# A change to a kernel

A Trainium2 kernel in Tile for eight cores. Each change is traced through the code before it is run; then its result is given, and at the end why.

## The inputs

From the reference program:

~~~python
kernel_name = 'mk_xattn_ffn_d1_seqx_r4_dd884b'
~~~

The reference program's inputs, by name, type and shape, before any split over the cores:

~~~text
x: bfloat16 [16, 100, 256]
ctx_1024: bfloat16 [16, 361, 256]
mask_Bx1x1xS2_ff1: bfloat16 [16, 1, 1, 361]
L0_xattn_wq: bfloat16 [256, 256]
L0_xattn_bq: bfloat16 [256]
L0_xattn_wk: bfloat16 [256, 256]
L0_xattn_bk: bfloat16 [256]
L0_xattn_wv: bfloat16 [256, 256]
L0_xattn_bv: bfloat16 [256]
L0_xattn_wo: bfloat16 [256, 256]
L0_xattn_bo: bfloat16 [256]
L0_ffn_norm_g: bfloat16 [256]
L0_ffn_norm_b: bfloat16 [256]
L0_ffn_slot_g: bfloat16 [256]
L0_ffn_slot_b: bfloat16 [256]
L0_ffn_scale: bfloat16 [1]
L0_ffn_slot_embeds: bfloat16 [16, 64, 256]
L0_ffn_Wg: bfloat16 [16, 256, 512]
L0_ffn_bg: bfloat16 [16, 512]
L0_ffn_Wu: bfloat16 [16, 256, 512]
L0_ffn_bu: bfloat16 [16, 512]
L0_ffn_Wd: bfloat16 [16, 512, 256]
L0_ffn_bd: bfloat16 [16, 256]
~~~

## The kernel

This version passes the check below.

~~~python
from concourse import mybir, bass
from concourse.masks import make_identity
from concourse.libnrt import (
    PhysicalAddress,
    get_dma_mask_from_physical,
    logical_to_physical_core_id,
)
BF = mybir.dt.bfloat16
F32 = mybir.dt.float32
I32 = mybir.dt.int32
ACT = mybir.ActivationFunctionType
ALU = mybir.AluOpType
AX = mybir.AxisListType
ENG = mybir.EngineType
CORES = ("core_a", "core_b", "hbm")
def input_shard_spec():
    return {
        "x": (CORES, None, None),
        "ctx_1024": (CORES, None, None),
        "mask_Bx1x1xS2_ff1": (CORES, None, None, None),
        "L0_ffn_slot_embeds": (CORES, None, None),
    }
B, N, D, S2, H, HD = 2, 100, 256, 361, 16, 16
E, SL, F = 16, 64, 512
KT = [(0, 128), (128, 128), (256, 105)]
EPS = 1e-5
LIM = 280.0
NW = 14
def kernel(tc, ins, outs):
    nc = tc.nc
    out = outs[0]
    x, ctx, mask = ins["x"], ins["ctx_1024"], ins["mask_Bx1x1xS2_ff1"]
    g = lambda n: ins["L0_" + n]
    with tc.sbuf_pool(name="cst", bufs=1) as cp, tc.sbuf_pool(name="rot", bufs=2) as rp:
        ident = cp.tile([128, 128], BF, name="ident")
        ones = cp.tile([128, 128], BF, name="ones")
        ones_row = ones[0:1, :]
        nhalf = cp.tile([128, 2], F32, name="nhalf")
        warm = cp.tile([1, 2], F32, name="warm")
        mrow = cp.tile([B, 384], BF, name="mrow")
        msel = cp.tile([B, B, N], BF, name="msel")
        x_sb = cp.tile([N, B, D], BF, name="x_sb")
        ctx_sb = cp.tile([128, B, 3, D], BF, name="ctx_sb")
        w_sb = {nm: cp.tile([128, 2, D], BF, name=nm + "_sb") for nm in ("wk", "wq", "wv", "wo")}
        se_sb = cp.tile([128, 1, D], BF, name="se_sb")
        rows = cp.tile([1, 2, D], BF, name="rows")
        vrow = cp.tile([10, 128], BF, name="vrow")
        sc_row = cp.tile([1, 1], BF, name="sc_row")
        brow = cp.tile([128, 128], BF, name="brow")
        row = lambda nm: g(nm)[:].rearrange("(o d) -> o d", o=1)
        def ld_w(nm):
            nc.sync.dma_start(out=w_sb[nm][:], in_=g("xattn_" + nm)[:, :].rearrange("(k p) d -> p k d", p=128))
        def ld_ctx(b):
            nc.sync.dma_start(out=ctx_sb[:, b, 0:2, :], in_=ctx[b, 0:256, :].rearrange("(t p) d -> p t d", p=128))
        ctx_ms = tc.manual_schedule(engines={ENG.PE, ENG.Activation, ENG.DVE, ENG.Pool, ENG.SP})
        ctx_ms.__enter__()
        make_identity(nc, ident[:])
        nc.vector.memset(ones[:], 1.0)
        nc.vector.memset(nhalf[:], -0.5)
        nc.vector.memset(mrow[:, S2:], 0.0)
        nc.sync.dma_start(out=x_sb[:], in_=x[:, :, :].rearrange("b n d -> n b d"))
        ld_ctx(0)
        nc.scalar.dma_start(out=ctx_sb[0:105, 0, 2, :], in_=ctx[0, 256:361, :])
        nc.scalar.activation(out=warm[:], in_=nhalf[0:1, 0:2], func=ACT.Exp)
        ld_w("wk")
        nc.gpsimd.dma_start(out=rows[:, 0, :], in_=row("xattn_bq"))
        nc.gpsimd.dma_start(out=mrow[:, 0:S2], in_=mask[:, 0, 0, :])
        ld_w("wq")
        ld_ctx(1)
        nc.sync.dma_start(out=ctx_sb[0:105, 1, 2, :], in_=ctx[1, 256:361, :])
        nc.sync.dma_start(out=se_sb[:, 0, :], in_=g("ffn_slot_embeds")[:, :, :].rearrange("e s d -> (e s) d"))
        ld_w("wv")
        ld_w("wo")
        vr = lambda i, nm: nc.gpsimd.dma_start(out=vrow[2 * i:2 * i + 2, :], in_=g(nm)[:].rearrange("(k p) -> k p", p=128))
        vr(0, "ffn_slot_g")
        vr(1, "ffn_slot_b")
        nc.gpsimd.dma_start(out=sc_row[:], in_=g("ffn_scale")[:].rearrange("(o d) -> o d", o=1))
        bo_row = cp.tile([1, D], BF, name="bo_row")
        def ld_late():
            vr(4, "xattn_bv")
            nc.gpsimd.dma_start(out=bo_row[:], in_=row("xattn_bo"))
            vr(2, "ffn_norm_g")
            vr(3, "ffn_norm_b")
            nc.gpsimd.memset(vaug[:, :, :, :, HD:HD + 1], 1.0)
            nc.gpsimd.dma_start(out=brow[0:64, :], in_=g("ffn_bg")[:, :].rearrange("e (c p) -> (e c) p", p=128))
            nc.gpsimd.dma_start(out=brow[64:128, :], in_=g("ffn_bu")[:, :].rearrange("e (c p) -> (e c) p", p=128))
            nc.gpsimd.dma_start(out=bd_sb[:], in_=g("ffn_bd")[:, :])
        bd_sb = cp.tile([16, D], BF, name="bd_sb")
        wg_sb, wu_sb, wd_sb = [], [], []
        def ld_experts():
            for e in range(E):
                t1 = cp.tile([128, 2, F], BF, tag="wg", bufs=NW, name="wg")
                t2 = cp.tile([128, 2, F], BF, tag="wu", bufs=NW, name="wu")
                t3 = cp.tile([128, 4, D], BF, tag="wd", bufs=NW, name="wd")
                if e == 0:
                    nc.gpsimd.memset(t1[:, 0, 0:1], 0.0)
                nc.sync.dma_start(out=t1[:], in_=g("ffn_Wg")[e].rearrange("(k p) f -> p k f", p=128))
                nc.sync.dma_start(out=t2[:], in_=g("ffn_Wu")[e].rearrange("(k p) f -> p k f", p=128))
                nc.sync.dma_start(out=t3[:], in_=g("ffn_Wd")[e].rearrange("(c p) o -> p c o", p=128))
                wg_sb.append(t1); wu_sb.append(t2); wd_sb.append(t3)
        hsel = cp.tile([128, 8], BF, name="hsel")
        hmask = cp.tile([128, 4], BF, name="hmask")
        xn = cp.tile([N, B, D], BF, name="xn")
        x1 = cp.tile([N, B, D], F32, name="x1")
        xnT = cp.tile([128, 2, B * N], BF, name="xnT")
        vcol = cp.tile([128, 10], F32, name="vcol")
        bvc = cp.tile([128, 2], BF, name="bvc")
        bcol = cp.tile([128, 128], F32, name="bcol")
        mb = cp.tile([128, B, 3], F32, name="mb")
        mbs = cp.tile([128, B, 3], F32, name="mbs")
        maxm = cp.tile([B, 1], F32, name="maxm")
        ctxT = cp.tile([128, B, 2, S2], BF, name="ctxT")
        KTt = cp.tile([128, B, 2, S2], BF, name="KTt")
        qbd = cp.tile([128, 2, B, 4, N], BF, name="qbd")
        vaug = cp.tile([128, B, 3, H, HD + 1], BF, name="vaug")
        se1 = cp.tile([128, 2, 128], BF, name="se1")
        seT = cp.tile([128, 8, 2, 128], BF, name="seT")
        PT = [cp.tile([128, 3, H * N], BF, name=f"pt{b}") for b in range(B)]
        on = cp.tile([N, B, D], BF, name="on")
        ot = cp.tile([128, B, 2, N], BF, name="ot")
        xn2 = cp.tile([N, B, D], BF, name="xn2")
        xhT = cp.tile([128, B, 2, N], BF, name="xhT")
        Ebn = cp.tile([N, B, E * SL], BF, name="Ebn")
        esum = cp.tile([N, B, E], BF, name="esum")
        esT = cp.tile([E, B, N], BF, name="esT")
        rs_ = cp.tile([N, B], F32, name="rs_")
        ET = cp.tile([128, B, 8, N], BF, name="ET")
        sT = cp.tile([128, 2, E, 128], BF, name="sT")
        every = cp.tile([N, 8, B * D], BF, name="every")
        def ln_stats_a(src, n, eps_a, eps_b, tag):
            P = src.shape[0]
            st = rp.tile([128, 2, 6], F32, name="st_" + tag, bufs=1)
            mv = rp.tile([128, 2, 2], F32, name="mv_" + tag, bufs=1)
            vv = rp.tile([128, 2], F32, name="vv_" + tag, bufs=1)
            for i in range(n):
                nc.vector.bn_stats(out=st[:P, i, :], in_=src[:, i, :])
                nc.vector.bn_aggr(out=mv[:P, i, :], in_=st[:P, i, :])
            nc.vector.tensor_scalar(out=vv[:P, :n], in0=mv[:P, :n, 1], scalar1=eps_a, scalar2=eps_b, op0=ALU.mult, op1=ALU.add)
            return mv, vv
        def ln_stats_b(vv, P, n, tag):
            rs = rp.tile([128, 2], F32, name="rs_" + tag, bufs=1)
            nc.gpsimd.tensor_tensor(out=rs[:P, :n], in0=vv[:P, :n], in1=nhalf[:P, :n], op=ALU.pow)
            return rs
        def ln_stats(src, n, eps_a, eps_b, tag):
            mv, vv = ln_stats_a(src, n, eps_a, eps_b, tag)
            return mv, ln_stats_b(vv, src.shape[0], n, tag)
        def ln_apply(eng, dst, src, mv, rs, i, P):
            eng.tensor_scalar(out=dst, in0=src, scalar1=mv[:P, i, 0:1], scalar2=rs[:P, i:i + 1], op0=ALU.subtract, op1=ALU.mult)
        sg = lambda k: vcol[:, 0 + k:1 + k]
        sb_ = lambda k: vcol[:, 2 + k:3 + k]
        ng = lambda k: vcol[:, 4 + k:5 + k]
        nb = lambda k: vcol[:, 6 + k:7 + k]
        class Gate:
            def __init__(self, b, p0, p1, accum=True):
                self.b, self.p0, self.n, self.accum = b, p0, p1 - p0, accum
            def logits(self, m):
                self.lt = lt = m[:, 0:self.n * N].rearrange("p (t n) -> p t n", t=self.n)
                for t in range(self.n):
                    for k in range(2):
                        nc.tensor.matmul(lt[:, t, :], seT[:, self.p0 + t, k, :], xhT[:, self.b, k, :], start=t == 0 and k == 0, stop=True, skip_group_check=True)
            def top(self):
                self.nmx = rp.tile([128, 4], BF, name="nmx", bufs=4)
                nc.vector.tensor_reduce(out=self.nmx[:, 0:self.n], in_=self.lt, axis=AX.X, op=ALU.max, negate=True)
            def shift(self):
                n = self.n
                nc.tensor.matmul(self.lt, ident[:], self.nmx[:, 0:n].rearrange("p (t o) -> p t o", o=1).broadcast_to([128, n, N]),
                                 start=False, stop=True, skip_group_check=True)
                self.DT = rp.tile([128, 4, N], BF, name="DT", bufs=5)
                self.cs = rp.tile([128, 4], F32, name="cs", bufs=5)
            def exp(self, t=None):
                if self.accum:
                    for t in range(self.n) if t is None else (t,):
                        nc.scalar.activation(out=self.DT[:, t, :], in_=self.lt[:, t, :], func=ACT.Exp, accum_out=self.cs[:, t:t + 1])
                else:
                    nc.scalar.activation(out=self.DT[:, 0:self.n, :], in_=self.lt, func=ACT.Exp)
            def norm(self):
                n = self.n
                DT, cs = self.DT[:, 0:n, :], self.cs[:, 0:n]
                if not self.accum:
                    nc.vector.tensor_reduce(out=cs, in_=DT, axis=AX.X, op=ALU.add)
                nc.vector.reciprocal(cs, cs)
                nc.vector.tensor_tensor(out=DT, in0=DT, in1=cs.rearrange("p (t o) -> p t o", o=1).broadcast_to([128, n, N]), op=ALU.mult)
            def flip(self, m, cpy):
                for t in range(self.n):
                    nc.tensor.transpose(m[:N, t * 128:(t + 1) * 128], self.DT[:, t, :], ident[:])
                self.Dn = rp.tile([N, 512], BF, name="Dn", bufs=5)
                cpy(self.Dn[:, 0:self.n * 128], m[:N, 0:self.n * 128])
            def slots(self, m, k, eng):
                b, w = self.b, self.n * 128
                nc.tensor.matmul(m[:, 0:w], xn2[:, b, k * 128:(k + 1) * 128], self.Dn[:, 0:w], start=True, stop=True)
                dst = sT[:, k, 2 * self.p0:2 * self.p0 + 2 * self.n, b * SL:(b + 1) * SL]
                src = m[:, 0:w].rearrange("p (e s) -> p e s", s=SL)
                if eng is nc.scalar:
                    nc.scalar.activation(out=dst, in_=src, func=ACT.Identity, bias=nb(k), scale=ng(k))
                else:
                    nc.vector.tensor_scalar(out=dst, in0=src, scalar1=ng(k), scalar2=nb(k), op0=ALU.mult, op1=ALU.add)
        class Combine:
            def __init__(self, b):
                self.b = b
                self.rmm = rp.tile([N, 1], F32, name="rmm")
            def logits(self, m):
                self.m = m
                for hf in range(2):
                    for k in range(2):
                        nc.tensor.matmul(m[:N, hf, :], xhT[:, self.b, k, :], seT[:, hf * 4:hf * 4 + 4, k, :], start=k == 0, stop=k == 1)
            def top(self):
                nc.vector.tensor_reduce(out=self.rmm[:], in_=self.m[:N, :, :], axis=AX.XY, op=ALU.max, negate=True)
            def exp(self):
                nc.scalar.activation(out=Ebn[:, self.b, :].rearrange("p (h c) -> p h c", h=2), in_=self.m[:N, :, :], func=ACT.Exp,
                                     bias=self.rmm[:], accum_out=rs_[:, self.b:self.b + 1])
            def flip(self, m, cpy):
                for p in range(8):
                    nc.tensor.transpose(m[:, p * N:(p + 1) * N], Ebn[:, self.b, p * 128:(p + 1) * 128], ident[:N, :N])
                cpy(ET[:, self.b, :, :], m[:, 0:8 * N].rearrange("p (e n) -> p e n", e=8))
            def expert_sums(self, hf):
                with nc.allow_low_precision("weights of the output bias"):
                    nc.vector.tensor_reduce(out=esum[:, self.b, hf * 8:hf * 8 + 8], in_=Ebn[:, self.b, hf * 512:(hf + 1) * 512].rearrange("p (e s) -> p e s", e=8), axis=AX.X, op=ALU.add)
        vcopy = lambda o, i: nc.vector.tensor_copy(o, i)
        acopy = lambda o, i: nc.scalar.copy(o, i)
        def av(b, o, hs):
            pt = PT[b]
            for h in hs:
                w = N if h % 8 == 7 else 128
                for t, (k0, kn) in enumerate(KT):
                    nc.tensor.matmul(o[:w, h * 17:(h + 1) * 17], pt[:kn, t, h * N:h * N + w], vaug[:kn, b, t, h, :], start=t == 0, stop=t == 2)
        def av_out(b, o):
            ov = o[:N, 0:H * 17].rearrange("p (h c) -> p h c", h=H)
            rz = rp.tile([N, H], F32, name="rz")
            nc.vector.reciprocal(rz[:], ov[:, :, 16])
            nc.vector.tensor_tensor(out=on[:, b, :].rearrange("p (h c) -> p h c", h=H), in0=ov[:, :, 0:HD],
                                    in1=rz[:].rearrange("p (h o) -> p h o", o=1).broadcast_to([N, H, HD]), op=ALU.mult)
        def wo_flip(b, m, cpy):
            mo = m[:].rearrange("p (k c) -> p k c", k=2)
            for k in range(2):
                nc.tensor.transpose(mo[:, k, 0:N], on[:, b, k * 128:(k + 1) * 128], ident[:N, :N])
            cpy(ot[:, b, :, :], mo[:, :, 0:N])
        def wo_mm(b, m):
            nc.tensor.matmul(m[:N, 0:D], ones_row[:, 0:N], rows[:, 1, :], start=True, stop=False)
            for k in range(2):
                nc.tensor.matmul(m[:N, 0:D], ot[:, b, k, :], w_sb["wo"][:, k, :], start=False, stop=k == 1)
            nc.vector.tensor_tensor(out=x1[:, b, :], in0=m[:N, 0:D], in1=x_sb[:, b, :], op=ALU.add)
        def ln2_stats(b):
            return ln_stats(x1[:, b:b + 1, :], 1, 1.0 + EPS, EPS * EPS, f"x1{b}")
        def ln2_apply(b, st):
            mv, rs = st
            ln_apply(nc.vector, xn2[:, b, :], x1[:, b, :], mv, rs, 0, N)
        def ln2_flip(b, m):
            for k in range(2):
                nc.tensor.transpose(m[:, k * 128:k * 128 + N], xn2[:, b, k * 128:(k + 1) * 128], ident[:N, :N])
            for k in range(2):
                nc.scalar.activation(out=xhT[:, b, k, :], in_=m[:, k * 128:k * 128 + N], func=ACT.Identity, bias=nb(k), scale=ng(k))
        with tc.psum_pool(name="psA", bufs=1) as pp:
            def m_tile(dt=F32):
                return pp.tile([128, 512] if dt == F32 else [128, 1024], dt, tag="m", bufs=4, name="m")
            def s_tile():
                return pp.tile([128, 2, 512], F32, tag="s", bufs=2, name="s")
            def ctx_flip(b):
                ms = [m_tile(BF), m_tile(BF)]
                for k in range(2):
                    for t, (k0, kn) in enumerate(KT):
                        nc.tensor.transpose(ms[k][:, k0:k0 + kn], ctx_sb[:kn, b, t, k * 128:(k + 1) * 128], ident[:kn, :kn])
                return ms
            def ctx_copy(b, ms, cpy):
                for k in range(2):
                    cpy[k](ctxT[:, b, k, :], ms[k][:, 0:S2])
            qmx = cp.tile([128, 2, B], F32, name="qmx")
            kmx = cp.tile([128, 2, B], F32, name="kmx")
            flag = [cp.tile([1, 1], I32, name=f"flag{b}") for b in range(B)]
            def k_mm(b, ms):
                for k in range(2):
                    for gg in range(2):
                        nc.tensor.matmul(ms[gg][:, 0:S2], w_sb["wk"][:, k, gg * 128:(gg + 1) * 128], ctxT[:, b, k, :], start=k == 0, stop=k == 1)
            def k_max(b, ms, gg):
                nc.vector.tensor_reduce(out=kmx[:, gg, b:b + 1], in_=ms[gg][:, 0:S2], axis=AX.X, op=ALU.max, apply_absolute_value=True)
            def k_out(b, ms, gg, cpy):
                cpy(KTt[:, b, gg, :], ms[gg][:, 0:S2])
            def q_mm(gg, m):
                for k in range(2):
                    nc.tensor.matmul(m[:, 0:B * N], w_sb["wq"][:, k, gg * 128:(gg + 1) * 128], xnT[:, k, :], start=k == 0, stop=False)
                nc.tensor.matmul(m[:, 0:B * N], rows[:, 0, gg * 128:(gg + 1) * 128], ones_row[:, 0:1].broadcast_to([1, B * N]), start=False, stop=True)
            def q_max(m, gg):
                nc.vector.tensor_reduce(out=qmx[:, gg, :], in_=m[:, 0:B * N].rearrange("p (b q) -> p b q", b=B), axis=AX.X, op=ALU.max, apply_absolute_value=True)
            qsb = cp.tile([128, 2, N], BF, name="qsb")
            def q_out(src, gg, b):
                nc.vector.tensor_tensor(
                    out=qbd[:, gg, b, :, :],
                    in0=src.rearrange("p (o q) -> p o q", o=1).broadcast_to([128, 4, N]),
                    in1=hmask[:].rearrange("p (j o) -> p j o", o=1).broadcast_to([128, 4, N]), op=ALU.mult)
            def guard_a(b):
                pr = rp.tile([128, 2, 8], BF, name="pr")
                kq = rp.tile([128, 2], F32, name="kq")
                nc.vector.tensor_tensor(out=kq[:], in0=kmx[:, :, b], in1=qmx[:, :, b], op=ALU.mult)
                nc.vector.tensor_tensor(out=pr[:], in0=hsel[:].rearrange("p (o h) -> p o h", o=1).broadcast_to([128, 2, 8]),
                                        in1=kq[:].rearrange("p (g o) -> p g o", o=1).broadcast_to([128, 2, 8]), op=ALU.mult)
                m = m_tile()
                nc.tensor.matmul(m[:, 0:16], ones[:], pr[:].rearrange("p g h -> p (g h)"), start=True, stop=True)
                return m
            def guard_b(b, m):
                bd = rp.tile([128, 1], F32, name="bd")
                nc.vector.tensor_reduce(out=bd[:], in_=m[:, 0:16], axis=AX.X, op=ALU.max)
                fl = rp.tile([128, 1], F32, name="fl")
                nc.vector.tensor_scalar(out=fl[:], in0=bd[:], scalar1=LIM, scalar2=-1e30, op0=ALU.is_gt, op1=ALU.mult)
                nc.vector.tensor_scalar(out=mbs[:, b, :], in0=mb[:, b, :], scalar1=fl[:], scalar2=None, op0=ALU.add)
                nc.vector.tensor_scalar(out=flag[b][:], in0=bd[0:1, :], scalar1=LIM, scalar2=None, op0=ALU.is_gt)
            def v_mm(b, t):
                k0, kn = KT[t]
                m = m_tile()
                for k in range(2):
                    nc.tensor.matmul(m[:kn, 0:D], ctxT[:, b, k, k0:k0 + kn], w_sb["wv"][:, k, :], start=k == 0, stop=k == 1)
                return m
            def v_proj(b, t, cpy):
                v_out(b, t, v_mm(b, t), cpy)
            def v_out(b, t, m, cpy):
                kn = KT[t][1]
                cpy(vaug[:kn, b, t, :, 0:HD], m[:kn, 0:D].rearrange("p (h c) -> p h c", h=H))
            S = {}
            def score(b, i):
                gg, t = i // 3, i % 3
                k0, kn = KT[t]
                s = S[b, i] = s_tile()
                for r in range(2):
                    nc.tensor.matmul(s[:kn, r, 0:4 * N], KTt[64 * r:64 * r + 64, b, gg, k0:k0 + kn],
                                     qbd[64 * r:64 * r + 64, gg, b, :, :], start=True, stop=True)
            def exp(b, i):
                gg, t = i // 3, i % 3
                kn = KT[t][1]
                nc.scalar.activation(
                    out=PT[b][:kn, t, gg * 8 * N:(gg + 1) * 8 * N].rearrange("p (r c) -> p r c", r=2),
                    in_=S.pop((b, i))[:kn, :, 0:4 * N], func=ACT.Exp, bias=mbs[:kn, b, t:t + 1], scale=0.25)
            def fallback(b):
                pt = PT[b]
                fv = nc.values_load(flag[b][0:1, 0:1], engines=[ENG.PE, ENG.Activation, ENG.DVE], skip_runtime_bounds_check_because="only compared with zero")
                with tc.If(fv != 0):
                    nm = rp.tile([N, H], BF, name="nm", bufs=1)
                    for h in range(H):
                        m = m_tile()
                        gg, r, j = h // 8, (h // 4) % 2, h % 4
                        nc.tensor.matmul(m[:N, 0:S2], qbd[64 * r:64 * r + 64, gg, b, j, :], KTt[64 * r:64 * r + 64, b, gg, :], start=True, stop=False)
                        nc.tensor.matmul(m[:N, 0:S2], msel[:, b, :], mrow[:, 0:S2], start=False, stop=True)
                        nc.vector.tensor_reduce(out=nm[:, h:h + 1], in_=m[:N, 0:S2], axis=AX.X, op=ALU.max, negate=True)
                    for gg in range(2):
                        dg = rp.tile([N, 8, N], BF, name="dg", bufs=1)
                        nc.vector.tensor_tensor(out=dg[:], in0=ident[:N, 0:N].rearrange("p (o q) -> p o q", o=1).broadcast_to([N, 8, N]),
                                                in1=nm[:, gg * 8:gg * 8 + 8].rearrange("p (h o) -> p h o", o=1).broadcast_to([N, 8, N]), op=ALU.mult)
                        for t, (k0, kn) in enumerate(KT):
                            for r in range(2):
                                m = m_tile()
                                nc.tensor.matmul(m[:kn, 0:4 * N], KTt[64 * r:64 * r + 64, b, gg, k0:k0 + kn],
                                                 qbd[64 * r:64 * r + 64, gg, b, :, :], start=True, stop=False)
                                nc.tensor.matmul(m[:kn, 0:4 * N], ones[:N, 0:kn], dg[:, 4 * r:4 * r + 4, :], start=False, stop=True)
                                c = (gg * 8 + r * 4) * N
                                nc.scalar.activation(out=pt[:kn, t, c:c + 4 * N], in_=m[:kn, 0:4 * N], func=ACT.Exp, bias=mb[:kn, b, t:t + 1], scale=0.25)
            def warm_up(n, m):
                for _ in range(n):
                    nc.tensor.matmul(m[:, 0:128], ones[:], ones[:], start=True, stop=True)
            sw = s_tile()
            warm_up(24, sw[:, 0, :])
            with nc.allow_low_precision("exact 0/1 sums"):
                nc.vector.tensor_reduce(out=hsel[:], in_=ident[:].rearrange("p (j c) -> p j c", j=8), axis=AX.X, op=ALU.add)
                nc.vector.tensor_tensor(out=hmask[:], in0=hsel[:, 0:4], in1=hsel[:, 4:8], op=ALU.add)
            nc.vector.tensor_copy(msel[:], ident[0:B, 0:B].rearrange("p (b o) -> p b o", o=1).broadcast_to([B, B, N]))
            mv, rs = ln_stats(x_sb, B, 1.0, EPS, "x")
            ld_late()
            ctx_copy(0, ctx_flip(0), [acopy, acopy])
            for b in range(B):
                ln_apply(nc.vector, xn[:, b, :], x_sb[:, b, :], mv, rs, b, N)
            m = m_tile(BF)
            mq = m[:].rearrange("p (k c) -> p k c", k=2)
            sk = s_tile()
            ks0 = [sk[:, 0, :], sk[:, 1, :]]
            k_mm(0, ks0)
            for b in range(B):
                for k in range(2):
                    nc.tensor.transpose(mq[:, k, b * N:(b + 1) * N], xn[:, b, k * 128:(k + 1) * 128], ident[:N, :N])
            acopy(xnT[:], mq[:, :, 0:B * N])
            nc.vector.tensor_reduce(out=maxm[:], in_=mrow[:, 0:S2], axis=AX.X, op=ALU.max)
            nc.vector.tensor_scalar(out=mrow[:, 0:S2], in0=mrow[:, 0:S2], scalar1=maxm[:], scalar2=4e9, op0=ALU.subtract, op1=ALU.mult)
            k_max(0, ks0, 0)
            k_max(0, ks0, 1)
            cm = ctx_flip(1)
            k_out(0, ks0, 0, acopy)
            k_out(0, ks0, 1, acopy)
            sq = s_tile()
            qs = [sq[:, 0, :], sq[:, 1, :]]
            for gg in range(2):
                q_mm(gg, qs[gg])
            q_max(qs[0], 0)
            q_max(qs[1], 1)
            vm = [v_mm(0, 0), v_mm(0, 1)]
            mg = guard_a(0)
            for t in range(3):
                nc.tensor.matmul(mg[:, 16 + 2 * t:18 + 2 * t], mrow[:, t * 128:(t + 1) * 128], ident[0:B, 0:B], start=True, stop=True)
            ctx_copy(1, cm, [acopy, acopy])
            for t in range(2):
                v_out(0, t, vm[t], acopy)
            vm = v_mm(0, 2)
            q_out(qs[0][:, 0:N], 0, 0)
            v_out(0, 2, vm, acopy)
            nc.vector.tensor_scalar(out=mb[:].rearrange("p b t -> p t b"), in0=mg[:, 16:22].rearrange("p (t b) -> p t b", b=B), scalar1=0.25, scalar2=None, op0=ALU.mult)
            guard_b(0, mg)
            score(0, 0)
            q_out(qs[1][:, 0:N], 1, 0)
            acopy(qsb[:], sq[:, :, N:2 * N])
            exp(0, 0)
            ks1 = [m_tile(), m_tile()]
            k_mm(1, ks1)
            score(0, 1)
            exp(0, 1)
            k_max(1, ks1, 0)
            k_max(1, ks1, 1)
            for gg in range(2):
                k_out(1, ks1, gg, vcopy)
            m = m_tile(BF)
            nc.tensor.transpose(m[:, 0:10], vrow[0:10, :], ident[:10, :10])
            ms = m_tile()
            nc.tensor.matmul(ms[:, 0:1], ones_row, sc_row[:], start=True, stop=True)
            score(0, 2)
            exp(0, 2)
            score(0, 3)
            exp(0, 3)
            mg = guard_a(1)
            smv, sst = ln_stats_a(se_sb, 1, 1.0, EPS, "se")
            vm = v_mm(1, 0)
            guard_b(1, mg)
            srs = ln_stats_b(sst, 128, 1, "se")
            q_out(qsb[:, 0, :], 0, 1)
            vcopy(vcol[:], m[:, 0:10])
            scl = rp.tile([128, 1], F32, name="scl", bufs=1)
            vcopy(scl[:], ms[:, 0:1])
            sen = rp.tile([128, D], BF, name="sen", bufs=1)
            ln_apply(nc.vector, sen[:], se_sb[:, 0, :], smv, srs, 0, 128)
            nc.vector.tensor_scalar(out=vcol[:, 0:4], in0=vcol[:, 0:4], scalar1=scl[:], scalar2=None, op0=ALU.mult)
            vcopy(bvc[:], vcol[:, 8:10])
            v_out(1, 0, vm, vcopy)
            score(0, 4)
            exp(0, 4)
            m = m_tile(BF)
            for k in range(2):
                nc.tensor.transpose(m[:, k * 128:(k + 1) * 128], sen[:, k * 128:(k + 1) * 128], ident[:])
            for k in range(2):
                nc.vector.tensor_scalar(out=se1[:, k, :], in0=m[:, k * 128:(k + 1) * 128], scalar1=sg(k), scalar2=sb_(k), op0=ALU.mult, op1=ALU.add)
            with tc.collective(replica_groups=[list(range(8))], shared_outs=[seT[:]], sems=1) as cc:
                (recv,) = cc.sems
                cc.remote_dma_broadcast_einops(seT[:].rearrange("p r k c -> p r (k c)"), se1[:].rearrange("p k c -> p (k c)"), remote_sem=recv, repeat="R p f -> S p R f")
                cc.wait_inc(recv, 16, acquire=[seT[:]])
            ld_experts()
            score(0, 5)
            exp(0, 5)
            q_out(qsb[:, 1, :], 1, 1)
            fallback(0)
            score(1, 0)
            exp(1, 0)
            v_proj(1, 1, vcopy)
            score(1, 1)
            exp(1, 1)
            v_proj(1, 2, vcopy)
            score(1, 2)
            exp(1, 2)
            o = m_tile()
            av(0, o, range(0, 4))
            score(1, 3)
            exp(1, 3)
            av(0, o, range(4, 8))
            score(1, 4)
            exp(1, 4)
            av(0, o, range(8, 14))
            score(1, 5)
            exp(1, 5)
            av(0, o, range(14, 16))
            av_out(0, o)
            m = m_tile()
            for k in range(2):
                nc.tensor.matmul(m[0:1, 0:D], bvc[:, k:k + 1], w_sb["wo"][:, k, :], start=k == 0, stop=k == 1)
            nc.vector.tensor_tensor(out=rows[:, 1, :], in0=m[0:1, 0:D], in1=bo_row[:], op=ALU.add)
            wo_flip(0, m_tile(BF), vcopy)
            fallback(1)
        G0a, G0b = Gate(0, 0, 4), Gate(0, 4, 8, False)
        G1a, G1b, G1c = Gate(1, 0, 2), Gate(1, 2, 4, False), Gate(1, 4, 8, False)
        C = [Combine(b) for b in range(B)]
        with tc.psum_pool(name="psB", bufs=1, reuse_waits="tile") as pp:
            def m_tile(dt=F32):
                return pp.tile([128, 512] if dt == F32 else [128, 1024], dt, tag="m", bufs=6, name="m2")
            def y_tile():
                return pp.tile([128, 2, 512], F32, tag="y", bufs=1, name="y")
            o = m_tile()
            wo_mm(0, m_tile())
            st0 = ln2_stats(0)
            av(1, o, range(0, 16))
            m = m_tile(BF)
            nc.tensor.transpose(m[:, 0:128], brow[:], ident[:])
            ln2_apply(0, st0)
            av_out(1, o)
            ln2_flip(0, m_tile(BF))
            wo_flip(1, m_tile(BF), vcopy)
            vcopy(bcol[:], m[:, 0:128])
            C[0].logits(y_tile())
            C[0].top()
            wo_mm(1, m_tile())
            G0a.logits(m_tile())
            st1 = ln2_stats(1)
            G0a.top()
            C[0].exp()
            G0a.shift()
            G0a.exp(0)
            G0a.exp(1)
            G0b.logits(m_tile())
            ln2_apply(1, st1)
            ln2_flip(1, m_tile(BF))
            G0a.exp(2)
            G0a.exp(3)
            G0b.top()
            G1a.logits(m_tile())
            G1a.top()
            C[1].logits(y_tile())
            G1a.shift()
            G1a.exp()
            G0a.norm()
            G0b.shift()
            G0b.exp()
            G1a.norm()
            C[1].top()
            G0a.flip(m_tile(BF), acopy)
            G1b.logits(m_tile())
            G1c.logits(m_tile())
            G1a.flip(m_tile(BF), vcopy)
            G1b.top()
            G1c.top()
            C[1].exp()
            G0a.slots(m_tile(), 0, nc.scalar)
            G0a.slots(m_tile(), 1, nc.scalar)
            G1a.slots(m_tile(), 0, nc.vector)
            G1a.slots(m_tile(), 1, nc.vector)
            G1b.shift()
            G1b.exp()
            G1c.shift()
            G1c.exp()
            y = y_tile()
            ga, hT, eo = {}, {}, {}
            def gate_up(e):
                pg = m_tile()
                pu = m_tile()
                for c in range(4):
                    for k in range(2):
                        nc.tensor.matmul(pg[:, c * 128:(c + 1) * 128], wg_sb[e][:, k, c * 128:(c + 1) * 128], sT[:, k, e, :], start=k == 0, stop=k == 1)
                for c in range(4):
                    for k in range(2):
                        nc.tensor.matmul(pu[:, c * 128:(c + 1) * 128], wu_sb[e][:, k, c * 128:(c + 1) * 128], sT[:, k, e, :], start=k == 0, stop=k == 1)
                ga[e] = rp.tile([128, 4, 128], BF, name="ga", bufs=3)
                hT[e] = rp.tile([128, 4, 128], BF, name="hT", bufs=3)
                for c in range(4):
                    nc.scalar.activation(out=ga[e][:, c, :], in_=pg[:, c * 128:(c + 1) * 128], func=ACT.Gelu, bias=bcol[:, e * 4 + c:e * 4 + c + 1])
                for c in range(4):
                    nc.vector.scalar_tensor_tensor(out=hT[e][:, c, :], in0=pu[:, c * 128:(c + 1) * 128], scalar=bcol[:, 64 + e * 4 + c:64 + e * 4 + c + 1],
                                                   in1=ga[e][:, c, :], op0=ALU.add, op1=ALU.mult)
            def down(e):
                po = m_tile()
                for c in range(4):
                    nc.tensor.matmul(po[:, 0:D], hT[e][:, c, :], wd_sb[e][:, c, :], start=c == 0, stop=c == 3)
                if e % 2 == 0:
                    eo[e // 2] = rp.tile([128, B, D], BF, name="eo", bufs=2)
                r = 64 * (e % 2)
                acopy(eo[e // 2][r:r + 64, 0, :], po[0:64, 0:D])
                vcopy(eo[e // 2][r:r + 64, 1, :], po[64:128, 0:D])
            def combine(p):
                for b in range(B):
                    nc.tensor.matmul(y[:N, b, 0:D], ET[:, b, p, :], eo[p][:, b, :], start=p == 0, stop=False)
            for i in range(E + 1):
                if i < E:
                    gate_up(i)
                if i >= 1:
                    down(i - 1)
                if i == 0:
                    G1b.norm()
                    G0b.norm()
                if i == 1:
                    G1b.flip(m_tile(BF), vcopy)
                    C[0].flip(m_tile(BF), acopy)
                if i == 2:
                    G1b.slots(m_tile(), 0, nc.vector)
                    G1b.slots(m_tile(), 1, nc.scalar)
                    C[1].flip(m_tile(BF), vcopy)
                if i == 3:
                    G0b.flip(m_tile(BF), acopy)
                    G1c.norm()
                if i == 4:
                    G1c.flip(m_tile(BF), acopy)
                    G0b.slots(m_tile(), 0, nc.vector)
                if i == 5:
                    G0b.slots(m_tile(), 1, nc.scalar)
                    G1c.slots(m_tile(), 0, nc.vector)
                if i == 6:
                    G1c.slots(m_tile(), 1, nc.scalar)
                if i == 7:
                    nc.gpsimd.memset(every[:], 0.0)
                if 7 <= i < 11:
                    C[(i + 1) % 2].expert_sums((i - 7) // 2)
                if i == 11:
                    m = m_tile(BF)
                    for b in range(B):
                        nc.tensor.transpose(m[:E, b * N:(b + 1) * N], esum[:, b, :], ident[:N, :N])
                    vcopy(esT[:], m[:E, 0:B * N].rearrange("p (b n) -> p b n", b=B))
                if i >= 4 and i % 2 == 0:
                    combine(i // 2 - 2)
                if i == 13:
                    for b in range(B):
                        nc.tensor.matmul(y[:N, b, 0:D], esT[:, b, :], bd_sb[:], start=False, stop=False)
            for b in range(B):
                nc.tensor.matmul(y[:N, b, 0:D], ET[:, b, 7, :], eo[7][:, b, :], start=False, stop=True)
            ctx_ms.__exit__(None, None, None)
            mine = cp.tile([N, B, D], BF, name="mine")
            ry = cp.tile([N, B], F32, name="ry")
            nc.vector.reciprocal(ry[:], rs_[:])
            for b in range(B):
                nc.vector.scalar_tensor_tensor(out=mine[:, b, :], in0=y[:N, b, 0:D], scalar=ry[:, b:b + 1], in1=x1[:, b, :], op0=ALU.mult, op1=ALU.add)
        ov = out[:, :, :].rearrange("(r b) n d -> n r b d", b=B)
        with tc.collective(replica_groups=[list(range(8))], shared_outs=[every[:]], sems=1) as cc:
            (recv,) = cc.sems
            for arm in tc.SwitchCoreId([ENG.Pool], n=256):
                rank = arm.logical % 8
                base = arm.logical - rank
                phys = [logical_to_physical_core_id(base + r, arm.node_id_4) for r in range(8)]
                masks = [get_dma_mask_from_physical(p, phys[0]) for p in phys]
                if rank:
                    pa = PhysicalAddress.from_phys(phys[0])
                    cc.remote_dma(every[:, rank, :], mine[:].rearrange("p b d -> p (b d)"), remote_sem=recv,
                                  pid=pa.pnc, routing_id=pa.rid, dma_engine_mask=masks[rank])
                else:
                    cc.wait_entry_barrier(synchronizes=[every[:]])
                    cc.wait_inc(recv, sum(bin(m).count("1") for m in masks[1:]), acquire=[every[:]])
        nc.sync.dma_start(out=ov[:, 0, :, :], in_=mine[:])
        nc.sync.dma_start(out=ov[:, 1:8, :, :], in_=every[:, 1:8, :].rearrange("p r (b d) -> p r b d", b=B))
~~~

## The check

Each version is built for the chip and then run in the instruction-level simulator with its race detector on. The run must end, and the outputs must be finite and agree with the reference within bounds. A version can fail by a data race, a semaphore race, a deadlock, NaN or inf, wrong values, a read of memory that it has not written, or a refusal by the build. The simulator fills memory that was never written with NaN and refuses most reads of bytes that still belong to an earlier tile. Tile gives a tile its slot at its first write; tiles of one tag take their slots in the order in which the code first writes them, while other ready work may be reordered; a deadlock over slots is found when the kernel is built.

## Change 1, to the kernel above

~~~diff
--- before.py
+++ after.py
@@ -238,6 +238,7 @@
             nc.tensor.matmul(m[:N, 0:D], ones_row[:, 0:N], rows[:, 1, :], start=True, stop=False)
             for k in range(2):
                 nc.tensor.matmul(m[:N, 0:D], ot[:, b, k, :], w_sb["wo"][:, k, :], start=False, stop=k == 1)
+        def wo_add(b, m):
             nc.vector.tensor_tensor(out=x1[:, b, :], in0=m[:N, 0:D], in1=x_sb[:, b, :], op=ALU.add)
         def ln2_stats(b):
             return ln_stats(x1[:, b:b + 1, :], 1, 1.0 + EPS, EPS * EPS, f"x1{b}")
@@ -251,7 +252,8 @@
                 nc.scalar.activation(out=xhT[:, b, k, :], in_=m[:, k * 128:k * 128 + N], func=ACT.Identity, bias=nb(k), scale=ng(k))
         with tc.psum_pool(name="psA", bufs=1) as pp:
             def m_tile(dt=F32):
-                return pp.tile([128, 512] if dt == F32 else [128, 1024], dt, tag="m", bufs=4, name="m")
+                return pp.tile([128, 512] if dt == F32 else [128, 1024], dt, tag="m", bufs=3, name="m")
+            ws = pp.tile([128, 512], F32, tag="w", bufs=1, name="ws")
             def s_tile():
                 return pp.tile([128, 2, 512], F32, tag="s", bufs=2, name="s")
             def ctx_flip(b):
@@ -286,13 +288,13 @@
                     out=qbd[:, gg, b, :, :],
                     in0=src.rearrange("p (o q) -> p o q", o=1).broadcast_to([128, 4, N]),
                     in1=hmask[:].rearrange("p (j o) -> p j o", o=1).broadcast_to([128, 4, N]), op=ALU.mult)
-            def guard_a(b):
+            def guard_a(b, m=None):
                 pr = rp.tile([128, 2, 8], BF, name="pr")
                 kq = rp.tile([128, 2], F32, name="kq")
                 nc.vector.tensor_tensor(out=kq[:], in0=kmx[:, :, b], in1=qmx[:, :, b], op=ALU.mult)
                 nc.vector.tensor_tensor(out=pr[:], in0=hsel[:].rearrange("p (o h) -> p o h", o=1).broadcast_to([128, 2, 8]),
                                         in1=kq[:].rearrange("p (g o) -> p g o", o=1).broadcast_to([128, 2, 8]), op=ALU.mult)
-                m = m_tile()
+                m = m_tile() if m is None else m
                 nc.tensor.matmul(m[:, 0:16], ones[:], pr[:].rearrange("p g h -> p (g h)"), start=True, stop=True)
                 return m
             def guard_b(b, m):
@@ -302,17 +304,13 @@
                 nc.vector.tensor_scalar(out=fl[:], in0=bd[:], scalar1=LIM, scalar2=-1e30, op0=ALU.is_gt, op1=ALU.mult)
                 nc.vector.tensor_scalar(out=mbs[:, b, :], in0=mb[:, b, :], scalar1=fl[:], scalar2=None, op0=ALU.add)
                 nc.vector.tensor_scalar(out=flag[b][:], in0=bd[0:1, :], scalar1=LIM, scalar2=None, op0=ALU.is_gt)
-            def v_mm(b, t):
+            def v_mm(b, t, m):
                 k0, kn = KT[t]
-                m = m_tile()
                 for k in range(2):
-                    nc.tensor.matmul(m[:kn, 0:D], ctxT[:, b, k, k0:k0 + kn], w_sb["wv"][:, k, :], start=k == 0, stop=k == 1)
-                return m
-            def v_proj(b, t, cpy):
-                v_out(b, t, v_mm(b, t), cpy)
+                    nc.tensor.matmul(m[:kn, :], ctxT[:, b, k, k0:k0 + kn], w_sb["wv"][:, k, :], start=k == 0, stop=k == 1)
             def v_out(b, t, m, cpy):
                 kn = KT[t][1]
-                cpy(vaug[:kn, b, t, :, 0:HD], m[:kn, 0:D].rearrange("p (h c) -> p h c", h=H))
+                cpy(vaug[:kn, b, t, :, 0:HD], m[:kn, :].rearrange("p (h c) -> p h c", h=H))
             S = {}
             def score(b, i):
                 gg, t = i // 3, i % 3
@@ -350,11 +348,10 @@
                                 nc.tensor.matmul(m[:kn, 0:4 * N], ones[:N, 0:kn], dg[:, 4 * r:4 * r + 4, :], start=False, stop=True)
                                 c = (gg * 8 + r * 4) * N
                                 nc.scalar.activation(out=pt[:kn, t, c:c + 4 * N], in_=m[:kn, 0:4 * N], func=ACT.Exp, bias=mb[:kn, b, t:t + 1], scale=0.25)
-            def warm_up(n, m):
+            def warm_up(n):
                 for _ in range(n):
-                    nc.tensor.matmul(m[:, 0:128], ones[:], ones[:], start=True, stop=True)
-            sw = s_tile()
-            warm_up(24, sw[:, 0, :])
+                    nc.tensor.matmul(ws[:, 0:128], ones[:], ones[:], start=True, stop=True)
+            warm_up(24)
             with nc.allow_low_precision("exact 0/1 sums"):
                 nc.vector.tensor_reduce(out=hsel[:], in_=ident[:].rearrange("p (j c) -> p j c", j=8), axis=AX.X, op=ALU.add)
                 nc.vector.tensor_tensor(out=hmask[:], in0=hsel[:, 0:4], in1=hsel[:, 4:8], op=ALU.add)
@@ -386,54 +383,64 @@
                 q_mm(gg, qs[gg])
             q_max(qs[0], 0)
             q_max(qs[1], 1)
-            vm = [v_mm(0, 0), v_mm(0, 1)]
+            v1, v2 = m_tile(), m_tile()
+            v_mm(0, 0, v1[:, 0:D])
+            v_mm(0, 1, v1[:, D:])
+            v_mm(0, 2, v2[:, 0:D])
             mg = guard_a(0)
             for t in range(3):
                 nc.tensor.matmul(mg[:, 16 + 2 * t:18 + 2 * t], mrow[:, t * 128:(t + 1) * 128], ident[0:B, 0:B], start=True, stop=True)
             ctx_copy(1, cm, [acopy, acopy])
-            for t in range(2):
-                v_out(0, t, vm[t], acopy)
-            vm = v_mm(0, 2)
+            v_out(0, 0, v1[:, 0:D], acopy)
+            v_out(0, 1, v1[:, D:], acopy)
+            v_mm(1, 0, v2[:, D:])
             q_out(qs[0][:, 0:N], 0, 0)
-            v_out(0, 2, vm, acopy)
+            v_out(0, 2, v2[:, 0:D], acopy)
+            v_out(1, 0, v2[:, D:], acopy)
             nc.vector.tensor_scalar(out=mb[:].rearrange("p b t -> p t b"), in0=mg[:, 16:22].rearrange("p (t b) -> p t b", b=B), scalar1=0.25, scalar2=None, op0=ALU.mult)
             guard_b(0, mg)
             score(0, 0)
             q_out(qs[1][:, 0:N], 1, 0)
             acopy(qsb[:], sq[:, :, N:2 * N])
             exp(0, 0)
+            v3 = m_tile()
             ks1 = [m_tile(), m_tile()]
             k_mm(1, ks1)
             score(0, 1)
             exp(0, 1)
+            v_mm(1, 1, v3[:, 0:D])
+            v_mm(1, 2, v3[:, D:])
             k_max(1, ks1, 0)
             k_max(1, ks1, 1)
             for gg in range(2):
                 k_out(1, ks1, gg, vcopy)
-            m = m_tile(BF)
-            nc.tensor.transpose(m[:, 0:10], vrow[0:10, :], ident[:10, :10])
-            ms = m_tile()
-            nc.tensor.matmul(ms[:, 0:1], ones_row, sc_row[:], start=True, stop=True)
             score(0, 2)
             exp(0, 2)
+            warm_up(3)
+            mg = guard_a(1, m_tile())
+            smv, sst = ln_stats_a(se_sb, 1, 1.0, EPS, "se")
+            m = mg[:, 32:43]
+            nc.tensor.matmul(m[:, 0:10], vrow[0:10, :], ident[:10, :10], start=True, stop=True)
+            nc.tensor.matmul(m[:, 10:11], ones_row, sc_row[:], start=True, stop=True)
             score(0, 3)
             exp(0, 3)
-            mg = guard_a(1)
-            smv, sst = ln_stats_a(se_sb, 1, 1.0, EPS, "se")
-            vm = v_mm(1, 0)
+            warm_up(5)
             guard_b(1, mg)
             srs = ln_stats_b(sst, 128, 1, "se")
-            q_out(qsb[:, 0, :], 0, 1)
             vcopy(vcol[:], m[:, 0:10])
             scl = rp.tile([128, 1], F32, name="scl", bufs=1)
-            vcopy(scl[:], ms[:, 0:1])
+            vcopy(scl[:], m[:, 10:11])
+            q_out(qsb[:, 0, :], 0, 1)
             sen = rp.tile([128, D], BF, name="sen", bufs=1)
             ln_apply(nc.vector, sen[:], se_sb[:, 0, :], smv, srs, 0, 128)
             nc.vector.tensor_scalar(out=vcol[:, 0:4], in0=vcol[:, 0:4], scalar1=scl[:], scalar2=None, op0=ALU.mult)
             vcopy(bvc[:], vcol[:, 8:10])
-            v_out(1, 0, vm, vcopy)
             score(0, 4)
             exp(0, 4)
+            warm_up(4)
+            score(0, 5)
+            exp(0, 5)
+            v_out(1, 1, v3[:, 0:D], vcopy)
             m = m_tile(BF)
             for k in range(2):
                 nc.tensor.transpose(m[:, k * 128:(k + 1) * 128], sen[:, k * 128:(k + 1) * 128], ident[:])
@@ -444,34 +451,36 @@
                 cc.remote_dma_broadcast_einops(seT[:].rearrange("p r k c -> p r (k c)"), se1[:].rearrange("p k c -> p (k c)"), remote_sem=recv, repeat="R p f -> S p R f")
                 cc.wait_inc(recv, 16, acquire=[seT[:]])
             ld_experts()
-            score(0, 5)
-            exp(0, 5)
-            q_out(qsb[:, 1, :], 1, 1)
+            warm_up(3)
             fallback(0)
             score(1, 0)
             exp(1, 0)
-            v_proj(1, 1, vcopy)
+            q_out(qsb[:, 1, :], 1, 1)
+            v_out(1, 2, v3[:, D:], vcopy)
+            warm_up(3)
             score(1, 1)
             exp(1, 1)
-            v_proj(1, 2, vcopy)
+            o = m_tile()
+            av(0, o, range(0, 4))
             score(1, 2)
             exp(1, 2)
-            o = m_tile()
-            av(0, o, range(0, 4))
+            warm_up(3)
+            av(0, o, range(4, 8))
             score(1, 3)
             exp(1, 3)
-            av(0, o, range(4, 8))
+            warm_up(3)
+            av(0, o, range(8, 12))
             score(1, 4)
             exp(1, 4)
-            av(0, o, range(8, 14))
-            score(1, 5)
-            exp(1, 5)
-            av(0, o, range(14, 16))
+            av(0, o, range(12, 16))
             av_out(0, o)
             m = m_tile()
             for k in range(2):
                 nc.tensor.matmul(m[0:1, 0:D], bvc[:, k:k + 1], w_sb["wo"][:, k, :], start=k == 0, stop=k == 1)
             nc.vector.tensor_tensor(out=rows[:, 1, :], in0=m[0:1, 0:D], in1=bo_row[:], op=ALU.add)
+            score(1, 5)
+            exp(1, 5)
+            warm_up(3)
             wo_flip(0, m_tile(BF), vcopy)
             fallback(1)
         G0a, G0b = Gate(0, 0, 4), Gate(0, 4, 8, False)
@@ -482,54 +491,57 @@
                 return pp.tile([128, 512] if dt == F32 else [128, 1024], dt, tag="m", bufs=6, name="m2")
             def y_tile():
                 return pp.tile([128, 2, 512], F32, tag="y", bufs=1, name="y")
-            o = m_tile()
-            wo_mm(0, m_tile())
+            yc = y_tile()
+            m, o, mw = m_tile(BF), m_tile(), m_tile()
+            nc.tensor.transpose(m[:, 0:128], brow[:], ident[:])
+            av(1, o, range(0, 8))
+            vcopy(bcol[:], m[:, 0:128])
+            wo_mm(0, mw)
+            wo_add(0, mw)
             st0 = ln2_stats(0)
-            av(1, o, range(0, 16))
-            m = m_tile(BF)
-            nc.tensor.transpose(m[:, 0:128], brow[:], ident[:])
+            av(1, o, range(8, 16))
             ln2_apply(0, st0)
+            ln2_flip(0, m_tile(BF))
             av_out(1, o)
-            ln2_flip(0, m_tile(BF))
             wo_flip(1, m_tile(BF), vcopy)
-            vcopy(bcol[:], m[:, 0:128])
-            C[0].logits(y_tile())
-            C[0].top()
-            wo_mm(1, m_tile())
-            G0a.logits(m_tile())
+            m0 = m_tile()
+            mw = m_tile()
+            G0a.logits(m0)
+            wo_mm(1, mw)
+            C[0].logits(yc)
+            G0a.top()
+            wo_add(1, mw)
+            G0a.shift()
+            G0a.exp()
             st1 = ln2_stats(1)
-            G0a.top()
-            C[0].exp()
-            G0a.shift()
-            G0a.exp(0)
-            G0a.exp(1)
             G0b.logits(m_tile())
+            G0b.top()
+            G0b.shift()
+            G0b.exp()
             ln2_apply(1, st1)
             ln2_flip(1, m_tile(BF))
-            G0a.exp(2)
-            G0a.exp(3)
-            G0b.top()
+            C[0].top()
             G1a.logits(m_tile())
+            C[0].exp()
             G1a.top()
-            C[1].logits(y_tile())
+            G0a.norm()
             G1a.shift()
             G1a.exp()
-            G0a.norm()
-            G0b.shift()
-            G0b.exp()
-            G1a.norm()
-            C[1].top()
-            G0a.flip(m_tile(BF), acopy)
+            f0, f1 = m_tile(BF), m_tile(BF)
+            C[1].logits(y_tile())
             G1b.logits(m_tile())
             G1c.logits(m_tile())
-            G1a.flip(m_tile(BF), vcopy)
+            G1a.norm()
+            G0a.flip(f0, acopy)
+            G1a.flip(f1, acopy)
+            C[1].top()
             G1b.top()
             G1c.top()
+            G1a.slots(m_tile(), 0, nc.scalar)
+            G1a.slots(m_tile(), 1, nc.scalar)
+            G0a.slots(m_tile(), 0, nc.scalar)
+            G0a.slots(m_tile(), 1, nc.vector)
             C[1].exp()
-            G0a.slots(m_tile(), 0, nc.scalar)
-            G0a.slots(m_tile(), 1, nc.scalar)
-            G1a.slots(m_tile(), 0, nc.vector)
-            G1a.slots(m_tile(), 1, nc.vector)
             G1b.shift()
             G1b.exp()
             G1c.shift()
~~~

### Trace

1. Hunks in order.
 - `wo_mm` loses its closing add, which becomes `wo_add(b, m)`.
 - psA tag `m` goes from 4 to 3 bufs, and a new one-bank tag `w` holds `ws`.
 - `guard_a` may take a given tile.
 - `v_mm` writes a given half-bank; `v_proj` goes.
 - `warm_up` writes `ws`; the `s` tile `sw` goes.
 - V of both batches is packed in `v1`, `v2`, `v3`, two products to a bank.
 - The vrow transpose becomes a matmul into `mg[:, 32:43]`, with the scale in column 10.
 - Scores, `av` ranges and warm-ups are reordered around `fallback`.
 - psB's opening is reordered: `yc`, `m0`, `mw`, `f0`, `f1`.

2. PSUM space. psA holds m 3 + w 1 + s 2×2 = 8 banks. psB keeps m 6 + y 2 = 8. Both equal the eight banks in the Trainium skill's PSUM page.

3. psA `m` slots A, B, C, in first-write order: `ctx_flip(0)` A, B; `mq` C; `cm` A, B once `ctx_copy(0)` has read. `v1` takes C after `acopy(xnT[:]...)`. `v2` then needs one of `cm`'s slots and `mg` the other, while `ctx_copy(1, cm, ...)` is written after both. Does PE wait on something that waits on PE? ACT's earlier work is the `k_out(0)` copies, whose matmuls precede, and the `cm` copies need only `cm`. ACT proceeds, PE resumes. No cycle.

4. Halves of one bank. `v_mm(0, 1, v1[:, D:])` starts a group with `start=k == 0` after the group in columns 0:256 is complete. A start clears written-bits over the bank, not data, and the first half gets no further accumulation. `v_mm(1, 0, v2[:, D:])` comes before `v_out(0, 2, v2[:, 0:D], acopy)`: PE write and ACT read share a bank, but it is one tile, and same-bank accesses of two engines within a tensor are ordered by Tile. Rows: t=2 writes `m[:105]` and reads `[:105]`; t=0 and 1 use 128. Widths 0:256 and 256:512 match the rearrange of 16×16. `ctxT[:, 1]` is filled by `ctx_copy(1)`, in the code before `v_mm(1, 0)`.

5. `v3`. Its `tile()` call precedes `ks1`, but its first write is `v_mm(1, 1, v3[:, 0:D])`, after `k_mm(1, ks1)`. By then `v1`, `v2` and `mg` are freed through `v_out(0,1)`, `v_out(1,0)` and `guard_b(0, mg)`, all earlier in the code and independent of these writes. So `ks1` takes two slots and `v3` the third. `guard_a(1, m_tile())` takes a `ks1` slot, freed by `k_out(1)` on DVE; the `sen` flip takes the other.

6. `v3` stays held across `fallback(0)`, since `v_out(1, 2, v3[:, D:], vcopy)` follows it. Could the 16 + 12 tiles in the fallback run out? Each is read by one DVE reduction or ACT exp before the next needs to exist, so two slots suffice, unless slots were handed out in strict rotation, where one of those tiles would ask for `v3`'s slot. The code before the change answers this: in psB, `G1b.logits` is followed by `G1c.logits`, `G1a.flip` and four `slots` tiles, six more first writes on a six-slot tag, all before `G1b.shift()` on PE. Rotation would have locked there, and that version passes. Slots come from a free pool, so two free ones serve.

7. `mg[:, 32:43]`. `vrow[0:10, :]` as stationary gives M=128, K=10; `ident[:10, :10]` moving gives 10 columns, the exact transpose in fp32. Column 10 is `ones_row` times `sc_row`. `guard_b(1, mg)` reads 0:16, finished before the new starts clear bits. All ten vrow rows are loaded by the `vr` calls, the last ones in `ld_late()`. `vcol` and `scl` read all 128 partitions, all written.

8. `s` tiles: `sk`, `sq`, then `score(0, 0)` over `sk`, freed by `k_max` and `k_out`. `score(0, 1)` takes `sq`'s place after `q_out(qs[1]...)` and `acopy(qsb...)`. From there each score waits on the exp two earlier, which ACT issues in order. Removing `sw` takes away no reader.

9. Operands moved later. `q_out(qsb[:, 1, :], 1, 1)` now follows `score(1, 0)`, and its first reader is `score(1, 3)`, gg = 1. `score(1, 0)` needs gg = 0, written by `q_out(qsb[:, 0, :], 0, 1)`. `vaug[:, 1]` t = 0, 1, 2 are all written before `av(1, ...)`; column 16 still comes from the Pool memset. `fallback(0)` stays after `exp(0, 5)`, and `fallback(1)` after `exp(1, 5)`. The `av(0)` ranges 0–4, 4–8, 8–12, 12–16 cover 16 heads. Each head is a closed group, and interleaved warm-ups start only in `ws`'s bank.

10. `wo_add`. Calls: `wo_mm(0, mw)`, `wo_add(0, mw)`, then `ln2_stats(0)`; `wo_mm(1, mw)`, `wo_add(1, mw)`, then `ln2_stats(1)`. x1 is written for both batches before it is read. `rows[:, 1, :]` is filled before psB.

11. psB `m`: brow 1, `o` 2, `mw` 3, `ln2_flip(0)` 4, `wo_flip(1)` 5, `m0` 6. The second `mw` reuses brow's slot after `vcopy(bcol...)`. G0b, `ln2_flip(1)` and G1a reuse `o`, the first `mw` and tile 4, all read by then. `f0` and `f1` are first written at the flips, after G1b and G1c. At that point G0a, G0b and G1a are released by their exps, so two held tiles leave four slots for two flips and four `slots` matmuls, whose readers follow directly.

12. psB `y`: `yc` is written by `C[0].logits(yc)` and read by `C[0].top()` and `C[0].exp()`, both before `C[1].logits(y_tile())` in the code. ACT reaches `C[0].exp` after G0a and G0b exps and the `ln2_flip(1)` copies, whose PE work precedes `C[1].logits`. `C[1].exp()` precedes `y`'s first combine. No ring.

13. Gate banks: does a start land between `logits` and `shift` in the same bank? Each gate has its own tile; `shift` with `start=False` adds to set bits. `nmx` has 4 bufs for five gates: the fifth, G1c, needs `G0a.shift`, earlier on PE. DT, cs and Dn have five. `G0a.exp()` loops over all four t, so every `cs` column is written before `norm`.

14. `ws` across the pools: only PE writes it and nothing reads it. psB tiles are first written by PE and wait on earlier tiles through `reuse_waits="tile"`. No open access remains.

15. No fault survives. The riskiest new access is `v3` held over `fallback(0)` with only three `m` slots; it closes on one-at-a-time use there and free-pool allocation. The forecast is a pass.

Verdict before the run: it passes the check (chance of passing: 85 in 100).

### Result

The version deadlocked.

~~~text
concourse.bass_interp.DeadlockException: Deadlock detected!
Tile m_508 (needed by I-506, BassTileConditionalBlock from kernel.py::331) is waiting for a slot of tag 'm' (without tag= or offset=, a tile's tag is its name) of pool 'psA' (bufs=3); only 1 of that tag's slots is held (by m_313), but this control-flow block can't start until as many are free as its body uses.
Tile wg_486 (needed by I-489, InstDMACopy from kernel.py::97) is waiting for a slot of tag 'wg' (without tag= or offset=, a tile's tag is its name) of pool 'cst' (bufs=14); all of that tag's slots are held by wg_401, wg_408, wg_414, wg_420, wg_426, wg_432, wg_438, wg_444, wg_450, wg_456, wg_462, wg_468, wg_474, wg_480.
If the tiles on a line above must be live at the same time, raise bufs= for their tag or give some of them another tag.
Core 0, ins I-490, InstDMACopy from kernel.py::98 deadlocked waiting for instruction I-489, InstDMACopy from kernel.py::97 to start in instruction I-490
Core 0, ins I-491, InstDMACopy from kernel.py::99 deadlocked waiting for instruction I-490, InstDMACopy from kernel.py::98 to start in instruction I-491
Core 0, ins I-495, InstDMACopy from kernel.py::97 deadlocked waiting for instruction I-491, InstDMACopy from kernel.py::99 to start in instruction I-495
Core 0, ins I-495, InstDMACopy from kernel.py::97 deadlocked waiting for instruction I-489, InstDMACopy from kernel.py::97 to start in instruction I-495
Core 0, ins I-496, InstDMACopy from kernel.py::98 deadlocked waiting for instruction I-495, InstDMACopy from kernel.py::97 to start in instruction I-496
Core 0, ins I-496, InstDMACopy from kernel.py::98 deadlocked waiting for instruction I-490, InstDMACopy from kernel.py::98 to start in instruction I-496
Core 0, ins I-497, InstDMACopy from kernel.py::99 deadlocked waiting for instruction I-496, InstDMACopy from kernel.py::98 to start in instruction I-497
[cut]
~~~

## Trying a fix

The message says the block I-506, one of the `fallback` conditionals, waits for `m` slots of psA for m_508: bufs=3, one held by m_313, and it cannot start until as many are free as its body uses. Before `fallback(0)`, `mg`, the `ks1` pair and the `sen` flip all have their last readers; only `v3` does not, so m_313 is `v3`. Its last reader, `v_out(1, 2, v3[:, D:], vcopy)`, stands after the block and cannot release it first. Two free slots are too few for a body that creates 28 such tiles. The change set this off by that read's place. The full `wg` tag is a consequence: slots wait for expert matmuls behind the block. The list is cut. A repair must release `v3` first; moving its read keeps the packing and three slots. `fallback(1)` has no tile held across it.

~~~diff
--- before.py
+++ after.py
@@ -452,4 +452,5 @@
                 cc.wait_inc(recv, 16, acquire=[seT[:]])
             ld_experts()
+            v_out(1, 2, v3[:, D:], vcopy)
             warm_up(3)
             fallback(0)
@@ -457,5 +458,4 @@
             exp(1, 0)
             q_out(qsb[:, 1, :], 1, 1)
-            v_out(1, 2, v3[:, D:], vcopy)
             warm_up(3)
             score(1, 1)
~~~

With both reads of `v3` before `fallback(0)`, all three `m` slots can be free when the block starts. The moved copy needs only `v_mm(1, 2, v3[:, D:])`, much earlier on PE, and writes `vaug` bytes first used by `av(1, ...)`, so it adds no ring and no space. `o` and the bias tile are read before `fallback(1)`. The remaining risk is a fault hidden in psB's new order, whose six-slot count holds on recount. Chance of passing: 88 in 100.

The patched version passed the check.

The pass confirms that moving the last read of `v3` before `fallback(0)` ends the deadlock, and shows no second fault behind it; the patched version was not run on a chip. The patch cures the fault for the check and keeps the packed banks and three slots. It gives up only the copy's place behind the block and `exp(1, 0)`. By the code, a place directly after `v_out(1, 1, v3[:, 0:D], vcopy)` would do too. Releasing `v3` before the block was not the only possible repair: the message also names another tag; with all eight banks of psA taken, a tag of its own for `v3` would need a bank freed first.

## Why change 1 failed

A conditional block is scheduled as one discrete unit, and, by the message, starts only when as many slots are free as its body uses. Before the change no `m` tile was open there: `v_proj(1, 1, vcopy)` took and read its tile after the block, so all four slots could be free.

On a chip. The build stops while the instructions are being ordered, so no program exists and nothing reaches a chip.

The trace in hindsight. Step 6 went wrong. It found the very place, `v3` held across `fallback(0)`, and closed it with "two free ones serve", because each tile in the body is read before the next is needed. That treated the body like straight-line code taking slots one by one. The psB argument about rotation concerned straight-line code and said nothing of a block. The rule about the block's start came only with the message.

Step 7's "finished before the new starts clear bits" holds for the matmul in `guard_a`, not for the read: `guard_b(1, mg)` is written after those starts. That does no harm, since a start clears bits and not data. Step 15 repeats step 6 as the closing line.

To carry over. When a change keeps a pool tile live across a `tc.If` whose body allocates from the same tag, count the slots free at the block's start against the slots that its whole body uses, as the message states the rule, not against what is live at one moment. That is a count of slots, not of tiles: the body here creates 28 `m` tiles, and the patched version passes with a tag of three slots.
